# A change to a kernel

A Trainium2 kernel in raw Bass. Each change is traced through the code before it is run; then its result is given, and at the end why.

## The inputs

The reference program's inputs, by name, type and shape:

~~~text
x: float32 [2, 1024, 256]
ctx_1024: float32 [2, 77, 256]
fside_1x16xSxS2_0: float32 [1, 16, 1024, 77]
mask_BxS2_bk0: bool [2, 77]
g_xattn: float32 [4]
g_ffn: float32 [4]
L0_xattn_Wq: float32 [256, 256]
L0_xattn_bq: float32 [256]
L0_xattn_Wk: float32 [256, 256]
L0_xattn_bk: float32 [256]
L0_xattn_Wv: float32 [256, 256]
L0_xattn_bv: float32 [256]
L0_xattn_Wp: float32 [256, 256]
L0_xattn_bp: float32 [256]
L0_ffn_W_fc: float32 [1024, 256]
L0_ffn_b_fc: float32 [1024]
L0_ffn_A_fc: float32 [16, 256]
L0_ffn_B_fc: float32 [1024, 16]
L0_ffn_W_proj: float32 [256, 1024]
L0_ffn_b_proj: float32 [256]
L0_ffn_A_proj: float32 [16, 1024]
L0_ffn_B_proj: float32 [256, 16]
L1_xattn_W_a: float32 [256, 256]
L1_xattn_W_p: float32 [100, 256]
L1_xattn_V_p: float32 [1, 100]
L1_ffn_ln_g: float32 [256]
L1_ffn_ln_b: float32 [256]
L1_ffn_w_qkv_l: float32 [256, 1536]
L1_ffn_w_out_l: float32 [512, 256]
L1_ffn_null_q: float32 [256]
L1_ffn_rt_q: float32 [1, 256]
L1_ffn_rt_kv: float32 [1, 256]
L1_ffn_rms_g: float32 [256]
L1_ffn_w_q_h: float32 [256, 512]
L1_ffn_w_kv_h: float32 [256, 8, 128]
L1_ffn_null_kv: float32 [2, 8, 64]
L1_ffn_w_out_h: float32 [512, 256]
L2_xattn_w_sim: float32 [768]
L2_xattn_b_sim: float32 [1]
L2_xattn_W_qv: float32 [1024, 256]
L2_xattn_b_qv: float32 [256]
L2_ffn_wf: float32 [256, 256]
L2_ffn_uf: float32 [256, 256]
L2_ffn_bf: float32 [256]
L2_ffn_wi: float32 [256, 256]
L2_ffn_ui: float32 [256, 256]
L2_ffn_bi: float32 [256]
L2_ffn_wc: float32 [256, 256]
L2_ffn_uc: float32 [256, 256]
L2_ffn_bc: float32 [256]
L2_ffn_wo: float32 [256, 256]
L2_ffn_uo: float32 [256, 256]
L2_ffn_bo: float32 [256]
L2_ffn_in_c: float32 [256]
L3_xattn_q_w: float32 [256, 256]
L3_xattn_q_b: float32 [256]
L3_xattn_k_w: float32 [256, 256]
L3_xattn_k_b: float32 [256]
L3_xattn_v_w: float32 [256, 256]
L3_xattn_v_b: float32 [256]
L3_xattn_o_w: float32 [256, 256]
L3_xattn_o_b: float32 [256]
L3_ffn_gate_w: float32 [16, 256]
L3_ffn_w1: float32 [16, 256, 128]
L3_ffn_w3: float32 [16, 256, 128]
L3_ffn_w2: float32 [16, 128, 256]
~~~

## The kernel

This version passes the check below. Parts that the changes do not touch are left out, as marked.

~~~python
from contextlib import ExitStack
import numpy as np
import concourse.bass as bass
from concourse import mybir
F32 = mybir.dt.float32
BF16 = mybir.dt.bfloat16
U8 = mybir.dt.uint8
I32 = mybir.dt.int32
ALU = mybir.AluOpType
ACT = mybir.ActivationFunctionType
AX = mybir.AxisListType
P = 128
B, S, D = 2, 1024, 256
NT = B * S // P
# ... lines 15 to 32 left out
NE, TOP, INTER = 16, 4, 128
# ... lines 34 to 53 left out
    at, out = 0, {}
# ... lines 55 to 117 left out
def build(nc, ins, out):
    ctx = ExitStack()
    with ctx:
# ... lines 121 to 183 left out
        NJ = B * S * TOP // P + NE
# ... lines 185 to 735 left out
        def ffn_setup_dve(dve):
            for k, name in enumerate(("fc", "proj")):
# ... lines 738 to 1447 left out
        NR = NG * HT
        PAD = HT // 2
        RT = carve([("s", (NG, HT)), ("u", (NG, HT)), ("sc", (NG, HT)), ("pos", (NG, HT)), ("one", (NG, HT)), ("sel", (NG, HT)),
# ... lines 1451 to 1453 left out
                    ("flow", (P,)), ("group", (NR,)), ("turned", (NR,)), ("which", (NG,)), ("col", (6,)),
# ... lines 1455 to 1511 left out
        def light_dve(dve, update_local):
# ... lines 1513 to 1531 left out
            group, turned, which = RT["group"][0:NR], RT["turned"][0:NR], RT["which"][0:NR]
# ... lines 1533 to 1543 left out
            def token_scores():
                for t in range(NT):
                    if t >= 2:
                        dve.wait_ge(sem("D_h_read"), 2 * (t - 1))
                    for k, rt in enumerate(("rtq", "rtkv")):
# ... lines 1549 to 1566 left out
            def route_setup():
                level0 = [float(np.log(np.float32(S)) - np.log(np.float32(k))) for k in keff]
                for rr, k in enumerate((NQ, NKV)):
# ... lines 1570 to 1580 left out
                link(ve.transpose(turned, part.to_broadcast([NR, NR])))
                link(ve.tensor_scalar(flow[:, 0:NR], group, 0.0, NEG, ALU.is_equal, ALU.mult))
                link(ve.tensor_tensor(turned, turned, flow[:, 0:NR], ALU.add))
                link(ve.tensor_reduce(m, turned, AX.X, ALU.max))
# ... lines 1585 to 1593 left out
            def rounds(first, count):
                for k in range(first, first + count):
# ... lines 1596 to 1601 left out
                    link(ve.transpose(turned, part.to_broadcast([NR, NR])))
                    share = ve.scalar_tensor_tensor(out=flow[:, 0:NR], in0=turned, scalar=1.0, in1=group, op0=ALU.mult, op1=ALU.mult,
# ... lines 1604 to 1627 left out
            def search(r):
                if r == 0:
                    dve.wait_ge(sem("D_row"), 16 * NG)
                turned_, step = RT["turned"], RT["rung"]
# ... lines 1632 to 1646 left out
            def mark():
# ... lines 1648 to 1654 left out
                for j, d in enumerate((1, 2, 4)):
# ... lines 1656 to 2337 left out
            def project_out(b, qc):
                pe.wait_ge(sem("D_oh"), b * NHU + (qc + 1) * HC)
                for c in range(HC):
                    mm = nc.tensor.matmul(ps[:, 7, D:2 * D], HWK["oT"][:, c, :], w["wouth"][:, c * D:(c + 1) * D],
                                          start=c == 0, stop=c == HC - 1)
                mm.then_inc(sem("D_yh_ps"), 1)
            def scatter(b, first, last):
                if first == 0:
                    pe.wait_ge(sem("D_routed"), (b + 1) * QC)
                    pe.wait_ge(sem("D_selT"), (b + 1) * 2 * QC)
                for t in range(first, last):
                    if t >= 4:
                        pe.wait_ge(sem("x_new"), b * HT + t - 3 + done("D", "x_new"))
                    for j in range(QC):
                        mm = nc.tensor.matmul(ps[:, 4 + t % 4, 0:D], HWK["selT"][:, j, t * P:(t + 1) * P], HWK["routed"][:, j, :],
                                              start=j == 0, stop=j == QC - 1)
                    mm.then_inc(sem("D_scat_ps"), 1)
            pe.wait_ge(sem("D_x_light"), NT)
            turn_keys(0)
            project_k(0, 0)
            turn_queries(0)
            for b in range(B):
                for c in range(1, HC):
                    project_k(b, c)
                if b:
                    scatter(0, 0, 4)
                project_v(b, 2)
                project_v(b, 3)
                if b:
                    scatter(0, 4, HT)
                project_q(b)
                project_v(b, 0)
                project_v(b, 1)
                null_scores(b)
                scores(b, 0)
                pe.wait_ge(sem("D_vh"), nth(b, KC, KC - 1))
                scores(b, 1)
                for u in range(NHU):
                    if u == 0:
                        pe.wait_ge(sem("D_sn"), b + 1)
                    turn_p(b, u)
                    if u == HC + 1:
                        project_out(b, 0)
                    if u + 2 < NHU:
                        scores(b, u + 2)
                    if b == 0 and u == NHU - 2:
                        turn_keys(1)
                    if b == 0 and u == NHU - 1:
                        turn_queries(1)
                    if u:
                        weigh_v(b, u - 1)
                weigh_v(b, NHU - 1)
                if b == 0:
                    project_k(1, 0)
                project_out(b, 1)
            scatter(B - 1, 0, HT)
        EW2 = DC * 2 * INTER
        EWID = EW2 + D
        MB = big[:, :].rearrange("p (e n) -> p e n", e=NE)
        TPAD, NHOT = HT, 4
        MW = carve([("pr", (NT, NE)), ("gt", (NT, NE)), ("eq", (NT, NE)), ("cum", (NT, NE)), ("mcs", (NT, NE)), ("nm", (NT,)),
                    ("slot", (NT, NE)),
                    ("top", (NT, 8)), ("u8", (NT, 8)), ("c16", (4, NT)), ("hi", (NT, TOP)), ("hi16", (NT * TOP // 2,)), ("lo16", (NT * TOP // 2,)), ("gate", (TOP, NT)),
                    ("id", (NT,)), ("pcol", (1,)), ("ce", (2 * NE,)), ("end", (2 * NE,)), ("off", (2 * NE,)), ("jump", (NE,)),
                    ("xT", (2, DC * P)), ("sg", (2, INTER)), ("act", (2, INTER)), ("actT", (2, P)), ("y", (3, 2, D)),
                    ("hot_lo", (NHOT, TOP * P // 2)), ("hot_hi", (NHOT, TOP * NJ // 2)),
                    ("hot_at", (NHOT, TOP * NJ // 2)), ("ej", (1,))])
        F16 = mybir.dt.float16
        HOT_LO = MW["hot_lo"].bitcast(F16).rearrange("p j (n k) -> p j n k", k=TOP)
        HOT_AT = MW["hot_at"].bitcast(F16).rearrange("p j (n k) -> p j n k", k=TOP)
        HOT_HI = MW["hot_hi"].bitcast(F16).rearrange("p j (n k) -> p j n k", k=TOP)
        HK = carve([("sel_pad", ((TPAD + NT) * NE // 2,)), ("cum0", ((TPAD + NT) * NE // 2,)), ("cum1", ((TPAD + NT) * NE // 2,)),
                    ("start", (NT, NE)), ("one32", (2 * NE,)), ("before", (P // 2,)), ("ones", (P // 2,))], dpack, at_d)
        HN = carve([("lo", (P * TOP // 2,)), ("hi", (NJ * TOP // 2,))], route)
        padded = lambda v: v.bitcast(BF16).rearrange("p (t e) -> p t e", e=NE)
        SEL_PAD, MCUM = padded(HK["sel_pad"]), [padded(HK["cum0"]), padded(HK["cum1"])]
        MSEL = SEL_PAD[:, TPAD:, :]
        BEFORE16, ONES16 = HK["before"].bitcast(BF16), HK["ones"].bitcast(BF16)
        LO16, HI16 = (HN[k].bitcast(F16).rearrange("p (n k) -> p n k", k=TOP) for k in ("lo", "hi"))
        XT_ALL = packs["F"][:, 0:HT * DC * B * P].rearrange("p (n k) -> p n k", n=HT)
# ... lines 2418 to 2423 stand in the diff
        NJ1 = (FIRST_T * P * TOP + NE * (P - 1)) // P
        FETCH_AT = (0, 2, 4, *range(8, NJT - 7, 8), NJT - 7, NJT - 3, NJT)
        FETCH_GROUPS = [range(a, b) for a, b in zip(FETCH_AT, FETCH_AT[1:])]
        FETCH_ROWS = bias_sb.rearrange("p j n -> p (j n)")[:, 0:NT * D].rearrange("p (r d) -> p r d", d=D)
        fetched = lambda j: hall[:, j % (2 * NT), :] if j % (2 * NT) < NT else FETCH_ROWS[:, j % (2 * NT) - NT, :]
        BACK_BUF = XT_ALL.rearrange("p n k -> p (n k)").rearrange("p (r d) -> p r d", d=D)
        XT_B, GU_B, AT_B, YT_B, LOGIT_B, RANK_B, COUNT_B, INV_B = (0, 1), (2, 3), (4, 5), (6, 7), 3, 5, 6, 7
        COLSUM = ps[:, INV_B, 0:NE]
        EJ_ROW = ps[0:1, COUNT_B, 0:P]
        per_t = lambda v: v.rearrange("p (t o) -> p t o", o=1).to_broadcast([P, NT, NE])
        per_e = lambda v: v.rearrange("p (o e) -> p o e", o=1).to_broadcast([P, NT, NE])
        def gate_turn(pe, n):
            pe.wait_ge(sem("x_new"), B * (n + 1) + done("G", "x_new"))
            if n >= 3:
                pe.wait_ge(sem("xT_ready"), nth(n - 3, 1, 0) + done("H", "xT_ready"))
            for b in range(B):
                for c in range(DC):
                    mm = nc.tensor.transpose(ps[:, n % 3, c * D + b * P:c * D + (b + 1) * P],
                                             x[:, n + b * HT, c * P:(c + 1) * P], ident)
            mm.then_inc(sem("xT_ps"), 1)
        def gate_colsum(pe):
            for c in range(DC):
                mm = nc.tensor.matmul(COLSUM, ones, pk["H"]["gate"][:, c * NE:(c + 1) * NE], start=c == 0, stop=c == DC - 1)
            mm.then_inc(sem("H_table_ps"), 1)
        def gate_logits(pe, n):
            pe.wait_ge(sem("xT_ready"), nth(n, 1, 0) + done("H", "xT_ready"))
            for b in range(B):
                t = n + b * HT
                for c in range(DC):
                    mm = nc.tensor.matmul(ps[:, LOGIT_B, t * NE:(t + 1) * NE], XT_ALL[:, n, c * D + b * P:c * D + (b + 1) * P],
                                          pk["H"]["gate"][:, c * NE:(c + 1) * NE], start=c == 0, stop=c == DC - 1)
            return mm
# ... lines 2456 to 2462 stand in the diff
            gate_logits(pe, 4)
            gate_turn(pe, 6)
            gate_logits(pe, 5)
            gate_turn(pe, 7)
            gate_logits(pe, 6)
            gate_logits(pe, HT - 1).then_inc(sem("H_table_ps"), 1)
            pe.wait_ge(sem("H_const"), 1)
            pe.wait_ge(sem("H_step"), 2)
            ranks = ps[:, RANK_B, 0:NT * NE].rearrange("p (t e) -> p t e", t=NT)
            nc.tensor.matmul(ranks, BEFORE16, MSEL, start=True, stop=False, skip_group_check=True)
            nc.tensor.matmul(ranks[:, 1:, :], ONES16, MCUM[1][:, TPAD:TPAD + NT - 1, :], start=False, stop=True, skip_group_check=True)
            nc.tensor.matmul(ps[:, COUNT_B, 0:2 * NE].rearrange("p (h e) -> p h e", h=2), ONES16,
                             MCUM[1][:, TPAD + FIRST_T - 1:TPAD + NT:NT - FIRST_T, :], start=True,
                             stop=True).then_inc(sem("H_table_ps"), 1)
            for t in range(NT):
                pe.wait_ge(sem("H_hot"), 2 * t + 2)
                pe.wait_ge(sem("H_hot_scaled"), t + 1)
                for k in range(TOP):
                    mm = nc.tensor.matmul(ps[:, INV_B, 0:NJ], HOT_LO[:, t % NHOT, :, k], HOT_HI[:, t % NHOT, :, k],
                                          start=t == 0 and k == 0, stop=t == NT - 1 and k == TOP - 1)
                mm.then_inc(sem("H_inv_ps"), 1)
                if t == NHOT:
                    pe.wait_ge(sem("H_step"), 4)
                    nc.tensor.transpose(EJ_ROW, MW["ej"], ident).then_inc(sem("H_table_ps"), 1)
            def turn_rows(j):
                for g, group in enumerate(FETCH_GROUPS):
                    if j == group.start:
                        pe.wait_ge(sem(f"H_fetch{g % NFS}"), 16 * sum(len(FETCH_GROUPS[h]) for h in range(g % NFS, g + 1, NFS)))
                if j >= 2:
                    pe.wait_ge(sem("H_xT"), j - 1)
                for c in range(DC):
                    mm = nc.tensor.transpose(ps[:, XT_B[j % 2], c * P:(c + 1) * P], fetched(j)[:, c * P:(c + 1) * P], ident)
                mm.then_inc(sem("H_gT_ps"), 1)
            def gate_up(j, at):
                pe.wait_ge(sem("H_xT"), j + 1)
                if j >= 2:
                    pe.wait_ge(sem("H_act"), j - 1)
                for c in range(DC):
                    mm = nc.tensor.matmul(ps[:, GU_B[j % 2], 0:2 * INTER], MW["xT"][:, j % 2, c * P:(c + 1) * P],
                                          big[:, bass.ds(at + c * 2 * INTER, 2 * INTER)], start=c == 0, stop=c == DC - 1)
                mm.then_inc(sem("H_gu_ps"), 1)
            def turn_act(j):
                pe.wait_ge(sem("H_act"), j + 1)
                if j >= 2:
                    pe.wait_ge(sem("H_aT"), j - 1)
                nc.tensor.transpose(ps[:, AT_B[j % 2], 0:P], MW["act"][:, j % 2, :], ident).then_inc(sem("H_aT_ps"), 1)
            def down(j, at):
                pe.wait_ge(sem("H_aT"), j + 1)
                if j >= 2:
                    pe.wait_ge(sem("H_y"), j - 1)
                nc.tensor.matmul(ps[:, YT_B[j % 2], 0:D], MW["actT"][:, j % 2, :], big[:, bass.ds(at + EW2, D)],
                                 start=True, stop=True).then_inc(sem("H_y_ps"), 1)
            NREG = 8
            regs = [[pe.alloc_register(f"expert{s}_{r}") for r in range(NREG)] for s in range(2)]
            def expert(j):
                m = j // NREG
                if j % NREG == 0:
                    pe.load(regs[m % 2], expert_at[0:1, m * NREG:(m + 1) * NREG])
                return pe.snap(regs[m % 2][j % NREG], min_val=0, max_val=(NE - 1) * EWID)
            pe.wait_ge(sem("H_step"), 5)
            turn_rows(0)
            at = {0: expert(0)}
            turn_rows(1)
            gate_up(0, at[0])
            for j in range(NJT):
                if j + 2 < NJT:
                    turn_rows(j + 2)
                if j + 1 < NJT:
                    at[j + 1] = expert(j + 1)
                    gate_up(j + 1, at[j + 1])
                turn_act(j)
                if j:
                    down(j - 1, at.pop(j - 1))
            down(NJT - 1, at.pop(NJT - 1))
        def moe_act(act):
            act.wait_ge(sem("H_step"), 1)
            for t in range(NT):
                nc.scalar.activation(hall[:, t, :], x[:, t, :], ACT.Identity, bias=MW["nm"][:, t:t + 1],
                                     scale=rstd[:, t, :]).then_inc(sem("xn_ready"), 1)
            act.wait_ge(sem("H_step"), 3)
# ... lines 2543 to 2563 left out
        def moe_dve(dve):
# ... lines 2565 to 2581 left out
            fourth = MW["top"][:, :, TOP - 1:TOP].to_broadcast([P, NT, NE])
# ... lines 2583 to 2589 left out
            link(ve.scalar_tensor_tensor(out=eq, in0=cum, scalar=float(TOP), in1=eq, op0=ALU.is_le, op1=ALU.mult))
            link(ve.tensor_tensor(MSEL, gt, eq, ALU.add))
            x0 = SEL_PAD
            for j, d in enumerate((1, 2, 4, 8)):
# ... lines 2594 to 2625 left out
            u4, hi = MW["u8"][:, :, 0:TOP], MW["hi"]
            hi16, lo16 = (MW[k].bitcast(F16).rearrange("p (t k) -> p t k", k=TOP) for k in ("hi16", "lo16"))
# ... lines 2628 to 2631 left out
            for t in range(NT):
                if t >= NHOT:
                    dve.wait_ge(sem("H_inv_ps"), t - NHOT + 1)
                over_n = lambda v, n: v[:, t, :].rearrange("p (o k) -> p o k", o=1).to_broadcast([P, n, TOP])
# ... lines 2636 to 2641 left out
                    ve.tensor_copy(expert_at[:, :], EJ_ROW[:, 0:NJ]).then_inc(sem("H_step"), 1)
            chain_dve.settle()
            dve.wait_ge(sem("H_inv_ps"), NT)
            ve.tensor_copy(tile_idx[:, :], ps[:, INV_B, 0:NJ]).then_inc(sem("H_step"), 1)
            def product(j):
                dve.wait_ge(sem("H_silu"), j + 1)
                ve.tensor_tensor(MW["act"][:, j % 2, :], MW["sg"][:, j % 2, :], ps[:, GU_B[j % 2], INTER:2 * INTER],
                                 ALU.mult).then_inc(sem("H_act"), 1)
            def take_aT(j):
                dve.wait_ge(sem("H_aT_ps"), j + 1)
                ve.tensor_copy(MW["actT"][:, j % 2, :], ps[:, AT_B[j % 2], 0:P]).then_inc(sem("H_aT"), 1)
            def take_y(j):
                i = j // 2
                dve.wait_ge(sem("H_y_ps"), j + 1)
                if j % 2 == 0 and i >= 3:
                    dve.wait_ge(sem(f"H_out{i % 3}"), 16 * (i // 3))
                ve.tensor_copy(MW["y"][:, i % 3, j % 2, :], ps[:, YT_B[j % 2], 0:D]).then_inc(sem("H_y"), 1)
            def weights(m):
                if m == 0:
                    ve.tensor_scalar(back_idx[:, :, :], u4, -1.0, None, ALU.add).then_inc(sem("H_step"), 1)
                elif m == 1:
                    link(ve.tensor_tensor(eq, pr, MSEL, ALU.mult))
                elif m == 2:
                    link(ve.tensor_reduce(c16[:, 3, :], eq, AX.X, ALU.add))
                elif m == 3:
                    link(ve.reciprocal(c16[:, 3, :], c16[:, 3, :]))
                elif m == 4:
                    link(ve.tensor_scalar(c16[:, 3, :], c16[:, 3, :], gates[:, 7:8], None, ALU.mult))
                elif m == 5:
                    link(ve.tensor_tensor(pr, pr, per_t(c16[:, 3, :]), ALU.mult))
                elif m < 6 + 3 * TOP:
                    k, step = (m - 6) // 3, (m - 6) % 3
                    if step == 0:
                        link(ve.tensor_copy(c16[:, 0, :], u4[:, :, k]))
                        link(ve.tensor_tensor(eq, MW["slot"], per_t(c16[:, 0, :]), ALU.is_equal))
                    elif step == 1:
                        link(ve.tensor_tensor(eq, eq, pr, ALU.mult))
                    else:
                        link(ve.tensor_reduce(MW["gate"][:, k, :], eq, AX.X, ALU.add))
            def add_back(t, k):
                if k == 0:
                    dve.wait_ge(sem(f"H_back{t % NBB}"), 16 * TOP * (t // NBB + 1))
                add = ve.scalar_tensor_tensor(out=x[:, t, :], in0=BACK_BUF[:, t % NBB * TOP + k, :], scalar=MW["gate"][:, k, t:t + 1],
                                              in1=x[:, t, :], op0=ALU.mult, op1=ALU.add)
                if k < TOP - 1:
                    link(add)
                else:
                    add.then_inc(sem("x_new"), 1)
            product(0)
            for j in range(NJT):
                if j + 1 < NJT:
                    product(j + 1)
                take_aT(j)
                if j:
                    take_y(j - 1)
                if j >= 4:
                    weights(j - 4)
                if j in IN_LOOP:
                    add_back(*IN_LOOP[j])
            take_y(NJT - 1)
            for n in range(len(IN_LOOP), NT * TOP):
                add_back(n // TOP, n % TOP)
        def moe_const_pool(pool):
            gp = nc.gpsimd
            pool.wait_ge(sem("x_new"), NT + done("D", "x_new"))
            pool.wait_ge(sem("const_in"), 48)
            for v in (SEL_PAD, MCUM[0], MCUM[1]):
                gp.memset(v[:, 0:TPAD, :], 0.0)
            gp.memset(HK["one32"], 1.0)
            gp.memset(HK["start"][:, :, 1:NE], 1.0)
            gp.memset(HK["start"][:, :, 0:1], 0.0)
            slots = pk["const"]["slots"]
            each_k = lambda v, n: v.rearrange("p (n o) -> p n o", o=1).to_broadcast([P, n, TOP])
            for out16, in32 in ((BEFORE16, pk["const"]["before"]), (ONES16, ones), (LO16, each_k(slots[:, 1:P + 1], P)),
                                (HI16, each_k(slots[:, 0:NJ], NJ))):
                made = gp.tensor_scalar(out16, in32, 1.0, 0.0, ALU.mult, ALU.add)
            made.then_inc(sem("H_const"), 1)
        def moe_pool(pool):
            gp = nc.gpsimd
            pool.wait_ge(sem("rows_out"), 64)
# ... lines 2722 to 2728 stand in the diff
                    pool.wait_ge(sem("H_gT_ps"), max(turned))
                gp.indirect_dma_start(out=fetched(j), out_offset=None, in_=hall_rows[:, :],
                                      in_offset=bass.IndirectOffsetOnAxis(ap=tile_idx[:, j:j + 1], axis=0)
                                      ).then_inc(sem(f"H_fetch{g % NFS}"), 16)
            def back(t, k):
                tiles = 2 * ((NJ1 + 1) // 2) if t < FIRST_T else NJT
                if t >= NBB and k == 0:
                    pool.wait_ge(sem("x_new"), t - NBB + 1 + done("H", "x_new"))
                gp.indirect_dma_start(out=BACK_BUF[:, t % NBB * TOP + k, :], out_offset=None, in_=expert_rows[0:tiles * P, :],
                                      in_offset=bass.IndirectOffsetOnAxis(ap=back_idx[:, t, k:k + 1], axis=0)
                                      ).then_inc(sem(f"H_back{t % NBB}"), 16)
            def stored(pairs):
                for i in range(3):
                    pool.wait_ge(sem(f"H_out{i}"), 16 * len(range(i, pairs, 3)))
            early = [(t, k) for t in range(FIRST_T) for k in range(TOP)]
            for j in range(NJT):
                fetch(j)
            pool.wait_ge(sem("H_step"), 7)
            stored((NJ1 + 1) // 2)
            for t, k in early:
                back(t, k)
            stored((NJT + 1) // 2)
            for t in range(FIRST_T, NT):
                for k in range(TOP):
                    back(t, k)
        def moe_sp(sp):
            out_v = out.rearrange("b (t p) d -> p (b t) d", p=P)
            for b in range(B):
                sp.wait_ge(sem("xn_ready"), (b + 1) * HT + done("H", "xn_ready"))
                sp.dma_start(hall_rows.rearrange("(t p) d -> p t d", p=P)[:, b * HT:(b + 1) * HT], hall[:, b * HT:(b + 1) * HT, :]
                             ).then_inc(sem("rows_out"), 16)
            for i in range((NJT + 1) // 2):
                n = min(2, NJT - 2 * i)
                sp.wait_ge(sem("H_y"), 2 * i + n)
                sp.dma_start(expert_rows[2 * i * P:(2 * i + n) * P].rearrange("(j p) d -> p j d", p=P),
                             MW["y"][:, i % 3, 0:n]).then_inc(sem(f"H_out{i % 3}"), 16)
            for i in range(NT // 2):
                sp.wait_ge(sem("x_new"), 2 * i + 2 + done("H", "x_new"))
                sp.dma_start(out_v[:, 2 * i:2 * i + 2, :], x[:, 2 * i:2 * i + 2, :]).then_inc(sem("out_done"), 16)
            sp.wait_ge(sem("out_done"), 16 * (NT // 2))
        chain_dve = None
        chain_pool = None
        @block.sync
        def _(sp):
            def load_x(tiles, name):
                for b in range(B):
                    sp.dma_start(x[:, b * HT + tiles.start:b * HT + tiles.stop, :],
                                 ins["x"][b, tiles.start * P:tiles.stop * P, :].rearrange("(t p) d -> p t d", p=P)).then_inc(sem(name), 16)
            load_x(FIRST, "x_in")
            sp.dma_start(packs["const"][:, :], ins["const"]).then_inc(sem("const_in"), 16)
            sp.dma_start(ctxT[:, :, :], ins["ctxT"]).then_inc(sem("const_in"), 16)
            sp.dma_start(gates[:, :], ins["gates"].partition_broadcast(P)).then_inc(sem("const_in"), 16)
            def load(name):
                sp.dma_start(packs[name][:, :], ins["pack_" + name]).then_inc(sem(f"{name}_in"), 16)
                if name in ROWS:
                    sp.dma_start(rows[name][:, :], ins["rows_" + name].partition_broadcast(P)).then_inc(sem(f"{name}_in"), 16)
            def load_bands():
                src, at = ins["pack_lora"], 0
                for name, whole, step in (("afc", D, lambda j: j // 2), ("bfcT", F0, lambda j: j % 2),
                                          ("aproj", F0, lambda j: j), ("bprojT", D, lambda j: 0)):
                    n = pk["lora"][name].shape[1]
                    for j in range(4):
                        sp.dma_start(pk["lora"][name][j * HB32:j * HB32 + RANK, :],
                                     src[:, at + step(j) * n:at + (step(j) + 1) * n]).then_inc(sem("B_in"), 16)
                    at += whole
            load("A")
            load_x(REST, "x_rest")
            sp.dma_start(ctxN[:, :, :], ins["ctx"].rearrange("b s d -> s b d")).then_inc(sem("C_in"), 16)
            sp.dma_start(mask8[:, :], ins["maskT"]).then_inc(sem("C_in"), 16)
            sp.dma_start(maskall8[:, :], ins["mask"].rearrange("b s -> (b s)").partition_broadcast(P)).then_inc(sem("C_in"), 16)
            for name in ("B", "C", "D", "E", "F"):
                load(name)
                if name == "B":
                    load_bands()
            mask_bias_sp(sp)
            route_sp(sp)
            sp.wait_ge(sem("x_new"), NT + done("D", "x_new"))
            load("G")
            load("H")
            for k in range(2):
# ... lines 2809 to 2955 left out
~~~

## The check

Each version is built for the chip and then run in the instruction-level simulator with its race detector on. The run must end, and the outputs must be finite and agree with the reference within bounds. A version can fail by a data race, a semaphore race, a deadlock, NaN or inf, wrong values, a read of memory that it has not written, or a refusal by the build. The simulator fills memory that was never written with NaN and refuses most reads of bytes that still belong to an earlier tile. The race detector takes semaphore waits and drains, with what follows from them, as order. Queue order serves between TensorE's matmuls and transposes, except in the row-tile case below; on another engine it does not order a compute instruction's write after an earlier compute instruction's read, whatever the distance. It also counts as data races, when nothing orders them, two engines on one PSUM bank and 32-partition quadrant, reads included; two matmuls from different row tiles of one tiling mode into one bank and quadrant; and two Pool instructions in which different Q7 cores both read or both write the same 16 partitions, the cores being counted from each operand's start partition. A wait on an engine's compute instruction covers its earlier compute instructions. Most reads of SBUF or PSUM bytes last written under another tensor's name are refused, padding included.

## Change 1, to the kernel above

~~~diff
--- before.py
+++ after.py
@@ -2418,6 +2418,7 @@
         tile_idx = sb("tile_idx", [P, NJ], mybir.dt.uint32)
         back_idx = sb("back_idx", [P, NT, TOP], mybir.dt.uint32)
         expert_at = sb("expert_at", [1, NJ], mybir.dt.int32)
+        LEAD = 16
         NFS, NBB = 4, 4
         FIRST_T = NT // 2
         NJT = (B * S * TOP + NE * (P - 1)) // P
@@ -2456,7 +2457,7 @@
         def gate_copy(act, n):
             act.wait_ge(sem("xT_ps"), nth(n, 1, 0) + done("H", "xT_ps"))
             nc.scalar.copy(XT_ALL[:, n, :], ps[:, n % 3, :]).then_inc(sem("xT_ready"), 1)
-        IN_LOOP = {NJ1 + at + k: (t, k) for t, at in enumerate((14, 20, 25)) for k in range(TOP)}
+        IN_LOOP = {NJ1 + at + k: (t, k) for t, at in enumerate((24, 28)) for k in range(TOP)}
         def moe_pe(pe):
             gate_logits(pe, 3)
             gate_turn(pe, 5)
@@ -2722,7 +2723,7 @@
             pool.wait_ge(sem("H_step"), 6)
             def fetch(j):
                 g = next(g for g, group in enumerate(FETCH_GROUPS) if j in group)
-                turned = [j - 2 * NT + 1] if j >= 2 * NT else []
+                turned = [j - LEAD + 1] if j >= LEAD else []
                 if j == FETCH_GROUPS[g].start and g >= NFS:
                     turned.append(FETCH_GROUPS[g - NFS].start + 1)
                 if turned:
~~~

### Trace

1. The hunks.
 - Hunk 1 adds the Python constant `LEAD = 16`.
 - Hunk 2 changes `IN_LOOP` from three tiles at offsets 14, 20, 25 to two at 24, 28. It touches which loop trip runs `add_back`, hence `H_back*`, `x_new`, `x`, `BACK_BUF`.
 - Hunk 3 changes the wait of `fetch(j)` on `H_gT_ps` from `j - 31` for j >= 32 to `j - 15` for j >= 16. It touches the slots of `hall` and `FETCH_ROWS`, and `H_fetch0..3`.

2. Constants. NT = 16, NJ = 80, FIRST_T = 8. NJT = (8192 + 2032)//128 = 79. NJ1 = (4096 + 2032)//128 = 47. FETCH_AT = 0, 2, 4, 8, 16, 24, 32, 40, 48, 56, 64, 72, 76, 79, which makes 13 groups, and NFS = 4.

3. Is a fetch slot overwritten before its reader is done? `fetched(j)` still uses j % 32, so row j replaces row j-32. The wait is now `H_gT_ps >= j - 15`, met when row j-16 has been transposed. For j = 32 that is 17, where the slot needs 1; for j = 78 it is 63, where the slot needs 47. PE increments in order, so the new wait implies the old one. Rows 16..31 gain a wait and lose none. Closed.

4. Can the shorter lead deadlock Pool against PE? `turn_rows(j)` at a group start waits for the whole group. Group 4 is rows 16..23: fetch(23) needs count 8, so rows 0..7 turned. PE waits for that group only at turn_rows(16), with rows 0..15 already issued. The largest group is 8 rows, so its last fetch needs the count start - 8, below the `start` turns issued by then. The last group: fetch(78) needs 63, and PE blocks at turn_rows(76) after 76 turns. Those turns need `H_xT`, and the PE stages between them need only rows already fetched. At the beginning fetch 0..15 carry no wait on turns. No cycle here.

5. Could two groups mix on one `H_fetch` semaphore? The group-start rule stays: `turned.append(FETCH_GROUPS[g - NFS].start + 1)` with `max(turned)`. For g = 4..12 the pairs are (1,1), (9,3), (17,5), (25,9), (33,17), (41,25), (49,33), (57,41), (61,49). The maximum always covers the second number, which proves that PE passed its wait on the earlier group. The PE counts are untouched. Closed.

6. The map `IN_LOOP`: keys 47+24+k = 71..74 give (0,0..3), and 75..78 give (1,0..3). No key repeats, and all lie below 79, so every entry is executed. `len(IN_LOOP)` is 8, and the tail starts at n = 8, which is (2,0). All 64 additions run once, in order.

7. Are the gates ready? `weights(j - 4)` ends at m = 17, so at j = 21, far before 71. `back_idx` is written at j = 4, which gives the `H_step` increment Pool awaits as 7. Later m values do nothing.

8. Does DVE wedge at j = 71 on `H_back0 >= 64`? Pool must first finish fetch(78), which needs count 63. DVE at that point has run product(72), which needs gate_up(72), issued in PE trip 71 after turn_rows(73): 74 turns. Pool then needs `stored(24)`: 128 on each `H_out`, pairs 0..23, rows 0..47. DVE has run take_y(70), so `H_y` is 71 and SP can store them without Pool. Then back(0..3) are issued without an `x_new` wait, and tiles 0 and 1 land. back(4,0) waits for `x_new` one past its base, given at j = 74; back(5,0) for two, given at j = 78; back(6,0) for the tail. Neither trip 71 nor 75 needs those. No cycle.

9. Do early gathers read unstored rows? For t < 8, tiles = 48, matching the 24 pairs. `take_y` waits for pair i-3's store before refilling the slot, so each `H_out` carries one store at a time and the count is exact. The Trainium skill's DMA page says that only the full increment means landed data, and full multiples of 16 are used.

10. `BACK_BUF` reuse: 4 x 4 x 256 = 4096 elements per partition, equal to 8 x 512 in `XT_ALL`. back(t) waits for add_back(t-4,3). Neighbours on DVE: (0,3) at j = 74 and (1,0) at j = 75 touch different tiles of `x`; (1,3) precedes take_y(78), on other memory. Additions within a tile keep `link`, whose definition is left out. `x_new` still counts tiles in order, so SP's output waits hold.

11. Could the name `LEAD` hide another use? No printed line uses it otherwise; the omitted lines cannot be checked.

12. Weighing: the riskiest point is DVE blocking in-loop while Pool still has throttled fetches. It closes because fetch(78) needs 63 turns and 74 exist. No fault follows from the printed lines; the forecast is a pass, with less prefetch.

Verdict before the run: it passes the check (chance of passing: 93 in 100).

### Result

The version passed the check. It also gave the right result on a Trainium2 chip.

## Why change 1 passed

A near version deadlocked:

~~~text
DeadlockException: Deadlock detected!
simulate(): machine quiescent with 18 timeline(s) still parked — deadlock:
  core 0 I-10287: parked on SemWait { wait: SyncWait { sync_type: semaphore, id: 250, ant_name: Some("H_act"), wait_mode: sem_ge_imm, wait_value: Some(64), wait_reg: None }, receive_overhead_ns: 12 }
  core 0 I-1097: parked on SemWait { wait: SyncWait { sync_type: semaphore, id: 147, ant_name: Some("H_gT_ps"), wait_mode: sem_ge_imm, wait_value: Some(67), wait_reg: None }, receive_overhead_ns: 8 }
[cut]
~~~

From that version to this one:

~~~diff
--- before.py
+++ after.py
@@ -2419,5 +2419,5 @@
         back_idx = sb("back_idx", [P, NT, TOP], mybir.dt.uint32)
         expert_at = sb("expert_at", [1, NJ], mybir.dt.int32)
-        LEAD = 12
+        LEAD = 16
         NFS, NBB = 4, 4
         FIRST_T = NT // 2
@@ -2458,5 +2458,5 @@
             act.wait_ge(sem("xT_ps"), nth(n, 1, 0) + done("H", "xT_ps"))
             nc.scalar.copy(XT_ALL[:, n, :], ps[:, n % 3, :]).then_inc(sem("xT_ready"), 1)
-        IN_LOOP = {NJ1 + at + k: (t, k) for t, at in enumerate((14, 20, 25)) for k in range(TOP)}
+        IN_LOOP = {NJ1 + at + k: (t, k) for t, at in enumerate((24, 28)) for k in range(TOP)}
         def moe_pe(pe):
             gate_logits(pe, 3)
~~~

The risk is a wait ring between the vector queue, TensorE and Pool, as `moe_pool` issues every `fetch(j)` before any `back(t, k)`. When DVE stops at `add_back(0, 0)` for `H_back0`, TensorE must still be able to make enough turns for Pool to finish fetching.

In the near version `IN_LOOP` starts at 47 + 14 = 61. By then DVE has run `product(62)`, so `H_act` is 63. In trip 63 TensorE issues `turn_rows(65)`, making 66 turns, then parks in `turn_act(63)` on `H_act` >= 64. With `LEAD = 12`, `fetch(78)` needs 78 - 12 + 1 = 67. The message prints both waits, 64 on `H_act` and 67 on `H_gT_ps`; it names no engines, so I-10287 is likely TensorE and I-1097 likely Pool. The ring misses by one turn.

Here `turned = [j - LEAD + 1] if j >= LEAD else []` asks 63, and the first `add_back` comes at trip 71, after `product(72)`. TensorE can then reach `turn_rows(75)`, 76 turns. Either edit alone would break this ring by the same count (not run). In the kernel before the change `fetch(78)` needed only 78 - 32 + 1 = 47 of 66, and Pool's highest wait was 49, the group-start wait of `fetch(76)`.

The rule, that a consumer must not block before the turns its producer awaits can be made, comes from the code's waits.

The trace in hindsight. Step 8 decided it: it tested the true ring, with 63 needed and 74 turns already guaranteed. That 74 is a lower bound; TensorE can reach 76 before `H_act` stops it.

Step 3 is false in "Rows 16..31 gain a wait": row 16 already waited for 1 as start of the fifth group, and still waits for 1. Row 24 already waited too, for 3, and now waits for 9. The conclusion that no wait is lost stands.

The other counts hold. Steps 10 and 11 leaned on left-out lines, for `link` and for other uses of `LEAD`; the build and run found no fault there. The chip gave the right result too.

To carry over. When a prefetch distance is shortened or a blocking consumer moved inside a loop, count the producer's last required turn against the turns still possible while that consumer is parked.
